# First full version of a fused gated-attention and ternary-FFN block in raw Bass, software-pipelined over eight token chunks with hand-placed semaphores

A Trainium2 kernel in raw Bass, reviewed for correctness before it was run.

## The reference

~~~python
import numpy as np
import jax
import jax.numpy as jnp
def _softmax(x, axis=-1):
    return jax.nn.softmax(x, axis=axis)
def _gelu(x):
    return jax.nn.gelu(x, approximate=True)
def _silu(x):
    return jax.nn.silu(x)
def _sigmoid(x):
    return jax.nn.sigmoid(x)
def _layernorm(x, axis=-1, eps=1e-05):
    m = jnp.mean(x, axis=axis, keepdims=True)
    v = jnp.var(x, axis=axis, keepdims=True)
    return (x - m) / jnp.sqrt(v + eps)
def _scatter_add(tgt, idx, src, axis=0):
    return tgt.at[idx].add(src)
def _segment_sum(src, seg, n):
    return jax.ops.segment_sum(src, seg, n)
kernel_name = 'mk_sandwich_d1_jaxref_r8_e66c07'
def setup_inputs(seed: int=0):
    np.random.seed(seed)
    _w = jnp.asarray
    def _L0_attn_setup():
        import math
        import jax, jax.numpy as jnp
        import numpy as np
        DIM = 128
        HID = 256
        QK = 128
        G = 32
        B, N = (4, 512)
        NUM_BUCKETS = 32
        MAX_DIST = 128
        def _rel_pos_bias(rel_emb, g, scale):
            pos = jnp.arange(g)
            rel = pos[None, :] - pos[:, None]
            n = -rel
            nb = NUM_BUCKETS // 2
            ret = (n < 0).astype(jnp.int32) * nb
            n = jnp.abs(n)
            max_exact = nb // 2
            is_small = n < max_exact
            val_large = max_exact + (jnp.log(jnp.maximum(n, 1).astype(jnp.float32) / max_exact) / math.log(MAX_DIST / max_exact) * (nb - max_exact)).astype(jnp.int32)
            val_large = jnp.minimum(val_large, nb - 1)
            bucket = ret + jnp.where(is_small, n, val_large)
            return rel_emb[bucket, 0] * scale
        def _layernorm(x, g, b, eps=1e-05):
            mu = jnp.mean(x, axis=-1, keepdims=True)
            var = jnp.mean((x - mu) ** 2, axis=-1, keepdims=True)
            return (x - mu) * jax.lax.rsqrt(var + eps) * g + b
        key = jax.random.key(seed)
        ks = jax.random.split(key, 8)
        return {'x': jax.random.normal(ks[0], (B, N, DIM), dtype=jnp.float32), 'ln_g': jnp.ones((DIM,), jnp.float32), 'ln_b': jnp.zeros((DIM,), jnp.float32), 'W_h': jax.random.normal(ks[1], (DIM, 2 * HID), jnp.float32) * 0.02, 'b_h': jnp.zeros((2 * HID,), jnp.float32), 'W_qk': jax.random.normal(ks[2], (DIM, QK), jnp.float32) * 0.02, 'b_qk': jnp.zeros((QK,), jnp.float32), 'os_gamma': jax.random.normal(ks[3], (4, QK), jnp.float32) * 0.02, 'os_beta': jnp.zeros((4, QK), jnp.float32), 'rel_emb': jax.random.normal(ks[4], (NUM_BUCKETS, 1), jnp.float32) * 0.02, 'W_out': jax.random.normal(ks[5], (HID, DIM), jnp.float32) * 0.02, 'b_out': jnp.zeros((DIM,), jnp.float32)}
    _L0_attn_in = _L0_attn_setup()
    def _L0_ffn_setup():
        import jax, jax.numpy as jnp
        import numpy as np
        D_IN, D_HID = (128, 512)
        def _ternary(key, shape):
            return jax.random.randint(key, shape, -1, 2).astype(jnp.float32)
        def _tlin(x, w, s):
            return jnp.einsum('bsi,oi->bso', x, w) * s
        key = jax.random.key(seed)
        ks = jax.random.split(key, 12)
        inv = lambda fan: 1.0 / np.sqrt(fan).astype(np.float32)
        return {'x': jax.random.normal(ks[0], (4, 256, D_IN), dtype=jnp.float32), 'w1_w': _ternary(ks[1], (D_HID, D_IN)), 'w1_s': jax.random.uniform(ks[2], (D_HID,), dtype=jnp.float32) * inv(D_IN), 'w2_w': _ternary(ks[3], (D_HID, D_IN)), 'w2_s': jax.random.uniform(ks[4], (D_HID,), dtype=jnp.float32) * inv(D_IN), 'h1_w': _ternary(ks[5], (D_HID, D_HID)), 'h1_s': jax.random.uniform(ks[6], (D_HID,), dtype=jnp.float32) * inv(D_HID), 'h2_w': _ternary(ks[7], (D_HID, D_HID)), 'h2_s': jax.random.uniform(ks[8], (D_HID,), dtype=jnp.float32) * inv(D_HID), 'w3_w': _ternary(ks[9], (D_IN, D_HID)), 'w3_s': jax.random.uniform(ks[10], (D_IN,), dtype=jnp.float32) * inv(D_HID)}
    _L0_ffn_in = _L0_ffn_setup()
    _d = {'L0_attn_x': _L0_attn_in['x'], 'L0_attn_ln_g': _L0_attn_in['ln_g'], 'L0_attn_ln_b': _L0_attn_in['ln_b'], 'L0_attn_W_h': _L0_attn_in['W_h'], 'L0_attn_b_h': _L0_attn_in['b_h'], 'L0_attn_W_qk': _L0_attn_in['W_qk'], 'L0_attn_b_qk': _L0_attn_in['b_qk'], 'L0_attn_os_gamma': _L0_attn_in['os_gamma'], 'L0_attn_os_beta': _L0_attn_in['os_beta'], 'L0_attn_rel_emb': _L0_attn_in['rel_emb'], 'L0_attn_W_out': _L0_attn_in['W_out'], 'L0_attn_b_out': _L0_attn_in['b_out'], 'L0_ffn_w1_w': _L0_ffn_in['w1_w'], 'L0_ffn_w1_s': _L0_ffn_in['w1_s'], 'L0_ffn_w2_w': _L0_ffn_in['w2_w'], 'L0_ffn_w2_s': _L0_ffn_in['w2_s'], 'L0_ffn_h1_w': _L0_ffn_in['h1_w'], 'L0_ffn_h1_s': _L0_ffn_in['h1_s'], 'L0_ffn_h2_w': _L0_ffn_in['h2_w'], 'L0_ffn_h2_s': _L0_ffn_in['h2_s'], 'L0_ffn_w3_w': _L0_ffn_in['w3_w'], 'L0_ffn_w3_s': _L0_ffn_in['w3_s']}
    _x0 = _d['L0_attn_x']
    _d['L0_attn_x'] = jax.random.normal(jax.random.fold_in(jax.random.key(seed), 1), (16, 256, 128), dtype=_x0.dtype)
    del _x0
    return _d
def reference(L0_attn_x, L0_attn_ln_g, L0_attn_ln_b, L0_attn_W_h, L0_attn_b_h, L0_attn_W_qk, L0_attn_b_qk, L0_attn_os_gamma, L0_attn_os_beta, L0_attn_rel_emb, L0_attn_W_out, L0_attn_b_out, L0_ffn_w1_w, L0_ffn_w1_s, L0_ffn_w2_w, L0_ffn_w2_s, L0_ffn_h1_w, L0_ffn_h1_s, L0_ffn_h2_w, L0_ffn_h2_s, L0_ffn_w3_w, L0_ffn_w3_s):
    def _L0_attn_ref(x, ln_g, ln_b, W_h, b_h, W_qk, b_qk, os_gamma, os_beta, rel_emb, W_out, b_out):
        import math
        import jax, jax.numpy as jnp
        import numpy as np
        DIM = 128
        HID = 256
        QK = 128
        G = 32
        B, N = (4, 512)
        NUM_BUCKETS = 32
        MAX_DIST = 128
        def _rel_pos_bias(rel_emb, g, scale):
            pos = jnp.arange(g)
            rel = pos[None, :] - pos[:, None]
            n = -rel
            nb = NUM_BUCKETS // 2
            ret = (n < 0).astype(jnp.int32) * nb
            n = jnp.abs(n)
            max_exact = nb // 2
            is_small = n < max_exact
            val_large = max_exact + (jnp.log(jnp.maximum(n, 1).astype(jnp.float32) / max_exact) / math.log(MAX_DIST / max_exact) * (nb - max_exact)).astype(jnp.int32)
            val_large = jnp.minimum(val_large, nb - 1)
            bucket = ret + jnp.where(is_small, n, val_large)
            return rel_emb[bucket, 0] * scale
        def _layernorm(x, g, b, eps=1e-05):
            mu = jnp.mean(x, axis=-1, keepdims=True)
            var = jnp.mean((x - mu) ** 2, axis=-1, keepdims=True)
            return (x - mu) * jax.lax.rsqrt(var + eps) * g + b
        b, n = (x.shape[0], x.shape[1])
        ng = n // G
        normed = _layernorm(x, ln_g, ln_b)
        hid = jax.nn.silu(normed @ W_h + b_h)
        v, gate = (hid[..., :HID], hid[..., HID:])
        qk = jax.nn.silu(normed @ W_qk + b_qk)
        heads = qk[..., None, :] * os_gamma + os_beta
        quad_q, lin_q, quad_k, lin_k = [heads[..., h, :] for h in range(4)]
        def grp(t):
            return t.reshape(b, ng, G, t.shape[-1])
        quad_q, quad_k, lin_q, lin_k, vg = map(grp, (quad_q, quad_k, lin_q, lin_k, v))
        sim = jnp.einsum('bgid,bgjd->bgij', quad_q, quad_k) / G
        sim = sim + _rel_pos_bias(rel_emb, G, QK ** 0.5)
        attn = jax.nn.relu(sim) ** 2
        quad_out = jnp.einsum('bgij,bgje->bgie', attn, vg)
        lin_kv = jnp.einsum('bgnd,bgne->bde', lin_k, vg) / n
        lin_out = jnp.einsum('bde,bgnd->bgne', lin_kv, lin_q)
        out = (quad_out + lin_out).reshape(b, n, HID)
        out = gate * out
        return out @ W_out + b_out + x
    def _L0_ffn_ref(x, w1_w, w1_s, w2_w, w2_s, h1_w, h1_s, h2_w, h2_s, w3_w, w3_s):
        import jax, jax.numpy as jnp
        import numpy as np
        D_IN, D_HID = (128, 512)
        def _ternary(key, shape):
            return jax.random.randint(key, shape, -1, 2).astype(jnp.float32)
        def _tlin(x, w, s):
            return jnp.einsum('bsi,oi->bso', x, w) * s
        h = jax.nn.silu(_tlin(x, w1_w, w1_s)) * _tlin(x, w2_w, w2_s)
        h = jax.nn.gelu(_tlin(h, h1_w, h1_s), approximate=False)
        h = jax.nn.gelu(_tlin(h, h2_w, h2_s), approximate=False)
        return _tlin(h, w3_w, w3_s)
    x = L0_attn_x
    x = x + _layernorm(_L0_attn_ref(_layernorm(x, axis=-1), L0_attn_ln_g, L0_attn_ln_b, L0_attn_W_h, L0_attn_b_h, L0_attn_W_qk, L0_attn_b_qk, L0_attn_os_gamma, L0_attn_os_beta, L0_attn_rel_emb, L0_attn_W_out, L0_attn_b_out), axis=-1)
    x = x + _layernorm(_L0_ffn_ref(_layernorm(x, axis=-1), L0_ffn_w1_w, L0_ffn_w1_s, L0_ffn_w2_w, L0_ffn_w2_s, L0_ffn_h1_w, L0_ffn_h1_s, L0_ffn_h2_w, L0_ffn_h2_s, L0_ffn_w3_w, L0_ffn_w3_s), axis=-1)
    return x
_drawn_inputs = setup_inputs
def setup_inputs(seed=0):
    import zlib
    import numpy as np
    out = dict(_drawn_inputs(seed))
    spreads = {'L0_attn_ln_g': (1.0, 0.6),
     'L0_attn_ln_b': (0.0, 0.8),
     'L0_attn_b_h': (0.0, 0.8),
     'L0_attn_b_qk': (0.0, 2.0),
     'L0_attn_os_beta': (0.0, 0.8),
     'L0_attn_b_out': (0.0, 0.8)}
    factors = {'L0_attn_W_h': 8.0,
     'L0_attn_W_qk': 8.0,
     'L0_attn_os_gamma': 8.0,
     'L0_attn_rel_emb': 8.0,
     'L0_attn_W_out': 8.0}
    for name, (base, spread) in spreads.items():
        noise = np.random.default_rng([zlib.crc32(name.encode()), seed]).standard_normal(out[name].shape)
        drawn = base * np.exp(spread * noise) if base else spread * noise
        out[name] = jnp.asarray(drawn.astype(out[name].dtype))
    for name, factor in factors.items():
        out[name] = (out[name] * factor).astype(out[name].dtype)
    return out
~~~

## The kernel

A first version; none has passed the check yet.

The kernel computes both sandwich layers (double layer norm, gated grouped attention, residual, then the gated FFN with two GELU layers, norm and residual) for 4096 tokens in chunks of 512. The attention of chunk i overlaps the FFN of chunk i-1 on all five engines, with explicit semaphores and all eight PSUM banks assigned by hand. Large products run as fp32r high/low splits to keep fp32 accuracy. The weight-low product is skipped by a run-time branch when the FFN weights are exact in fp32r. Layer-norm gain and bias are folded into the projection weights and biases, and large scratch buffers are aliased so that everything fits in SBUF.

~~~python
from contextlib import ExitStack
import numpy as np
import concourse.bass as bass
from concourse import mybir
P = 128
DIM = 128
HID = 256
FFN = 512
TOKENS = 4096
ROW = 256
GROUP = 32
CHUNK = 512
CHUNKS = TOKENS // CHUNK
TILES = CHUNK // P
ROWS = CHUNK // ROW
KF = FFN // P
KH = HID // P
BUCKETS = 32
MAX_DIST = 128
EPS = 1e-5
MASKED = -1e38
W1, W2, H1, H2, W3 = 0, FFN, 2 * FFN, 2 * FFN + KF * FFN, 2 * FFN + 2 * KF * FFN
FFN_COLS = W3 + KF * DIM
FFN_PIECES = [(W1, H1), (H1, H2), (H2, FFN_COLS)]
WV, WG, WQK, WOUT = 0, HID, 2 * HID, 2 * HID + DIM
ATT_COLS = WOUT + KH * DIM
C_LNG, C_LNB, C_BG, C_BQK, C_GAMMA, C_BETA = 0, 1, 2, 4, 5, 9
C_S1, C_S2, C_SH1, C_SH2, C_S3 = 13, 17, 21, 25, 29
VEC_COLS = 30
QUAD_Q, LIN_Q, QUAD_K, LIN_K = range(4)
F32 = mybir.dt.float32
F32R = mybir.dt.float32r
I32 = mybir.dt.int32
ALU = mybir.AluOpType
ACT = mybir.ActivationFunctionType
AX_X = mybir.AxisListType.X
def build(nc, x, att_w, ffn_w, vectors, bias_v, b_out, rel_emb, one_hot, identity, out):
    ctx = ExitStack()
    with ctx:
        def sb(name, shape, dt=F32):
            return ctx.enter_context(nc.sbuf_tensor(name, shape, dt))
        def sem(name):
            return ctx.enter_context(nc.semaphore(name))
        att = sb("att", [P, ATT_COLS])
        att_hi = sb("att_hi", [P, WOUT], F32R)
        att_lo = sb("att_lo", [P, WOUT], F32R)
        ffn = sb("ffn", [P, FFN_COLS])
        ffn_hi = sb("ffn_hi", [P, FFN_COLS], F32R)
        ffn_lo = sb("ffn_lo", [P, FFN_COLS], F32R)
        vec = sb("vec", [P, VEC_COLS])
        ident = sb("ident", [P, P])
        rel = sb("rel", [BUCKETS, 1])
        rel_bias = sb("rel_bias", [P, P])
        bout = sb("bout", [P, DIM])
        BR = GROUP + 1
        lnb_pair = sb("lnb_pair", [P, BR])
        bias_raw = sb("bias_raw", [BR, HID])
        bias_sum = sb("bias_sum", [BR, HID])
        bias_rnd = sb("bias_rnd", [BR, HID], F32R)
        bias_rows = sb("bias_rows", [BR, HID], F32R)
        ones_r = sb("ones_r", [BR, P], F32R)
        bias_gqk = sb("bias_gqk", [P, KH + 1])
        ones = sb("ones", [P, 1])
        minus_half = sb("minus_half", [P, 2 * TILES])
        lo_sums = sb("lo_sums", [P, len(FFN_PIECES)])
        lo_total = sb("lo_total", [1, 1])
        lo_flag = sb("lo_flag", [1, 1], I32)
        x_in = sb("x_in", [P, TILES, DIM])
        x_res = sb("x_res", [P, TILES, DIM])
        x_norm = sb("x_norm", [P, TILES, DIM])
        x_norm_b = sb("x_norm_b", [P, TILES, DIM])
        x_hat = sb("x_hat", [P, TILES, DIM])
        xt_hi = sb("xt_hi", [P, CHUNK], F32R)
        xt_lo = sb("xt_lo", [P, CHUNK], F32R)
        qk_t = sb("qk_t", [P, CHUNK])
        v_tok = sb("v_tok", [P, TILES, HID])
        gate_t = sb("gate_t", [P, KH, CHUNK])
        head_t = sb("head_t", [P, 4, CHUNK])
        lin_k = sb("lin_k", [P, TILES, DIM])
        lin_kv = sb("lin_kv", [P, ROWS, HID])
        sim_b = sb("sim_b", [P, TILES, P])
        attn = sb("attn", [P, TILES, P])
        gated_t = sb("gated_t", [P, KH, CHUNK])
        y_att = sb("y_att", [P, TILES, DIM])
        y_hat = sb("y_hat", [P, TILES, DIM])
        x1 = sb("x1", [P, TILES, DIM])
        x1_hat = sb("x1_hat", [P, TILES, DIM])
        x1_res = sb("x1_res", [P, TILES, DIM])
        x1t_hi = sb("x1t_hi", [P, CHUNK], F32R)
        x1t_lo = sb("x1t_lo", [P, CHUNK], F32R)
        silu_h0 = sb("silu_h0", [P, 2 * KF, CHUNK])
        silu_t, h0 = silu_h0[:, 0:KF, :], silu_h0[:, KF:2 * KF, :]
        hot = silu_h0[0:BUCKETS, :, :].rearrange("b m n -> b (m n)").rearrange("b (q k) -> b q k", k=P)
        h0_hi = sb("h0_hi", [P, KF, CHUNK], F32R)
        h0_lo = sb("h0_lo", [P, KF, CHUNK], F32R)
        gelu_t = sb("gelu_t", [P, KF, CHUNK])
        att_g = gelu_t[:, 0:2, :].rearrange("p m n -> p (m n)")[:, 0:WOUT]
        g1_hi = sb("g1_hi", [P, KF, CHUNK], F32R)
        g1_lo = sb("g1_lo", [P, KF, CHUNK], F32R)
        g2_hi, g2_lo = h0_hi, h0_lo
        z_t = sb("z_t", [P, CHUNK])
        z_hat = sb("z_hat", [P, TILES, DIM])
        y_out = sb("y_out", [P, TILES, DIM])
        bn = {n: sb(f"bn_{n}", [P, TILES, 6]) for n in ("x", "att", "x1", "ffn")}
        mv = {n: sb(f"mv_{n}", [P, TILES, 2]) for n in ("x", "att", "x1", "ffn")}
        arg = {n: sb(f"arg_{n}", [P, 2 * TILES]) for n in ("x", "att", "x1", "ffn")}
        rstd = {n: sb(f"rstd_{n}", [P, 2 * TILES]) for n in ("x", "att", "x1", "ffn")}
        bank = [ctx.enter_context(nc.psum_tensor(f"bank{b}", [P, CHUNK], F32)) for b in range(8)]
        B_LAST, B_V, B_KV, B_GATE, B_SIM, B_TURN, B_TOK = 0, (1, 2), 5, (4, 5), 4, 6, 7
        vec_in, att_in, x_loaded, res_loaded = sem("vec_in"), sem("att_in"), sem("x_loaded"), sem("res_loaded")
        rel_in, ident_in, bout_in, bias_in = sem("rel_in"), sem("ident_in"), sem("bout_in"), sem("bias_in")
        ffn_in = [sem(f"ffn_in{p}") for p in range(len(FFN_PIECES))]
        out_free = sem("out_free")
        waits_passed = sem("waits_passed")
        consts_set, att_scaled, att_rounded, att_split = (
            sem("consts_set"), sem("att_scaled"), sem("att_rounded"), sem("att_split"))
        lnb_set, bias_ps, bias_added, bias_split = sem("lnb_set"), sem("bias_ps"), sem("bias_added"), sem("bias_split")
        rel_ps, rel_set, gqk_set = sem("rel_ps"), sem("rel_set"), sem("gqk_set")
        ffn_rounded, ffn_split, lo_summed, lo_ps, lo_total_set, lo_flag_set = (
            sem("ffn_rounded"), sem("ffn_split"), sem("lo_summed"), sem("lo_ps"), sem("lo_total_set"),
            sem("lo_flag_set"))
        bn_done = {n: sem(f"bn_done_{n}") for n in bn}
        mv_done = {n: sem(f"mv_done_{n}") for n in bn}
        arg_done = {n: sem(f"arg_done_{n}") for n in bn}
        rstd_done = {n: sem(f"rstd_done_{n}") for n in bn}
        x_normed, x_hat_set, norm_b_set = sem("x_normed"), sem("x_hat_set"), sem("norm_b_set")
        xt_ps, xt_hi_set, xt_lo_set = sem("xt_ps"), sem("xt_hi_set"), sem("xt_lo_set")
        qk_ps, v_ps, gate_ps = sem("qk_ps"), sem("v_ps"), sem("gate_ps")
        qk_set, v_set, gate_set = sem("qk_set"), sem("v_set"), sem("gate_set")
        lin_k_head, quad_heads, lin_q_head = sem("lin_k_head"), sem("quad_heads"), sem("lin_q_head")
        lin_k_ps, lin_k_set, kv_ps, kv_set = sem("lin_k_ps"), sem("lin_k_set"), sem("kv_ps"), sem("kv_set")
        sim_ps, sim_biased, attn_set = sem("sim_ps"), sem("sim_biased"), sem("attn_set")
        mix_ps, gated_set = sem("mix_ps"), sem("gated_set")
        proj_ps, y_att_set, y_hat_set, x1_set, x1_hat_set = (
            sem("proj_ps"), sem("y_att_set"), sem("y_hat_set"), sem("x1_set"), sem("x1_hat_set"))
        x1_kept, x1t_ps, x1t_hi_set, x1t_lo_set = (
            sem("x1_kept"), sem("x1t_ps"), sem("x1t_hi_set"), sem("x1t_lo_set"))
        w1_ps, w2_ps, silu_set = sem("w1_ps"), sem("w2_ps"), sem("silu_set")
        h0_set, h0_hi_set, h0_lo_set = sem("h0_set"), sem("h0_hi_set"), sem("h0_lo_set")
        h1_ps, gelu1_set, g1_hi_set, g1_lo_set = sem("h1_ps"), sem("gelu1_set"), sem("g1_hi_set"), sem("g1_lo_set")
        h2_ps, gelu2_set, g2_hi_set, g2_lo_set = sem("h2_ps"), sem("gelu2_set"), sem("g2_hi_set"), sem("g2_lo_set")
        w3_ps, z_set, z_tok_ps, z_hat_set, out_ready = (
            sem("w3_ps"), sem("z_set"), sem("z_tok_ps"), sem("z_hat_set"), sem("out_ready"))
        x_chunks = x.rearrange("(c t p) d -> c p t d", p=P, t=TILES)
        out_chunks = out.rearrange("(c t p) d -> c p t d", p=P, t=TILES)
        def col(c, n=1):
            return vec[:, c:c + n]
        def cols(t):
            return slice(t * P, (t + 1) * P)
        def flat(buffer):
            return buffer[:, :, :].rearrange("p t d -> p (t d)")
        block = ctx.enter_context(nc.Block())
        @block.sync
        def _(sp):
            def load_x(i):
                if not (isinstance(i, int) and i == 0):
                    sp.wait_ge(x_hat_set, i)
                    sp.wait_ge(x_normed, i)
                sp.dma_start(x_in[:, :, :], x_chunks[i]).then_inc(x_loaded, 16)
            def load_residual(i):
                if not (isinstance(i, int) and i == 0):
                    sp.wait_ge(x1_set, i)
                sp.dma_start(x_res[:, :, :], x_chunks[i]).then_inc(res_loaded, 16)
            def store(f):
                sp.wait_ge(out_ready, f + 1)
                sp.dma_start(out_chunks[f], y_out[:, :, :]).then_inc(out_free, 16)
            sp.sem_inc(out_free, 16)
            load_x(0)
            sp.dma_start(vec[:, :], vectors).then_inc(vec_in, 16)
            sp.dma_start(ident[:, :], identity).then_inc(ident_in, 16)
            load_residual(0)
            for p, (a, b) in enumerate(FFN_PIECES):
                sp.dma_start(ffn[:, a:b], ffn_w[:, a:b]).then_inc(ffn_in[p], 16)
            load_x(1)
            load_residual(1)
            load_x(2)
            with sp.Fori(1, CHUNKS - 2) as i:
                load_residual(i + 1)
                store(i - 1)
                load_x(i + 2)
            load_residual(CHUNKS - 1)
            for f in range(CHUNKS - 3, CHUNKS):
                store(f)
            sp.wait_ge(out_free, 16 * (CHUNKS + 1))
        @block.tensor
        def _(pe):
            def turn_x_hat(i):
                pe.wait_ge(x_hat_set, i + 1)
                for t in range(TILES):
                    last = pe.transpose(bank[B_TURN][:, cols(t)], x_hat[:, t, :], ident[:, :])
                last.then_inc(xt_ps, 1)
            def project_qk(i):
                pe.wait_ge(xt_hi_set, i + 1)
                pe.wait_ge(xt_lo_set, i + 1)
                if not (isinstance(i, int) and i == 0):
                    pe.wait_ge(y_att_set, i)
                ps = bank[B_TOK][:, :]
                w = slice(WQK, WQK + DIM)
                pe.matmul(ps, att_hi[:, w], xt_hi[:, :], start=True, stop=False)
                pe.matmul(ps, att_hi[:, w], xt_lo[:, :], start=False, stop=False)
                pe.matmul(ps, att_lo[:, w], xt_hi[:, :], start=False, stop=True).then_inc(qk_ps, 1)
            def project_v_and_gate(i):
                w = slice(WV, WV + HID)
                for t in range(TILES):
                    ps = bank[B_V[t // 2]][:, (t % 2) * HID:(t % 2 + 1) * HID]
                    pe.matmul(ps, xt_hi[:, cols(t)], att_hi[:, w], start=True, stop=False)
                    pe.matmul(ps, xt_lo[:, cols(t)], att_hi[:, w], start=False, stop=False)
                    pe.matmul(ps, xt_hi[:, cols(t)], att_lo[:, w], start=False, stop=False)
                    last = pe.matmul(ps, ones_r[:, :], bias_rows[:, :], start=False, stop=True)
                    if t % 2:
                        last.then_inc(v_ps, 1)
                for k in range(KH):
                    ps = bank[B_GATE[k]][:, :]
                    w = slice(WG + k * P, WG + (k + 1) * P)
                    pe.matmul(ps, att_hi[:, w], xt_hi[:, :], start=True, stop=False)
                    pe.matmul(ps, att_hi[:, w], xt_lo[:, :], start=False, stop=False)
                    pe.matmul(ps, att_lo[:, w], xt_hi[:, :], start=False, stop=True).then_inc(gate_ps, 1)
            def keys_and_similarities(i):
                pe.wait_ge(quad_heads, i + 1)
                pe.wait_ge(gate_set, KH * i + KH)
                for t in range(TILES):
                    last = pe.matmul(bank[B_SIM][:, cols(t)], head_t[:, QUAD_K, cols(t)],
                                     head_t[:, QUAD_Q, cols(t)], start=True, stop=True)
                last.then_inc(sim_ps, 1)
                pe.wait_ge(lin_k_head, i + 1)
                if not (isinstance(i, int) and i == 0):
                    pe.wait_ge(x1t_lo_set, i)
                for t in range(TILES):
                    last = pe.transpose(bank[B_TURN][:, cols(t)], head_t[:, LIN_K, cols(t)], ident[:, :])
                last.then_inc(lin_k_ps, 1)
                pe.wait_ge(lin_k_set, i + 1)
                pe.wait_ge(v_set, 2 * i + 2)
                for r in range(ROWS):
                    for t in range(2):
                        last = pe.matmul(bank[B_KV][:, r * HID:(r + 1) * HID], lin_k[:, 2 * r + t, :],
                                         v_tok[:, 2 * r + t, :], start=(t == 0), stop=(t == 1))
                last.then_inc(kv_ps, 1)
            def mix(i):
                pe.wait_ge(kv_set, i + 1)
                pe.wait_ge(lin_q_head, i + 1)
                pe.wait_ge(attn_set, i + 1)
                for k in range(KH):
                    for r in range(ROWS):
                        pe.matmul(bank[B_GATE[k]][:, r * ROW:(r + 1) * ROW],
                                  lin_kv[:, r, k * P:(k + 1) * P],
                                  head_t[:, LIN_Q, r * ROW:(r + 1) * ROW], start=True, stop=False)
                        for t in (2 * r, 2 * r + 1):
                            last = pe.matmul(bank[B_GATE[k]][:, cols(t)], v_tok[:, t, k * P:(k + 1) * P],
                                             attn[:, t, :], start=False, stop=(t % 2 == 1))
                    last.then_inc(mix_ps, 1)
            def project_out(i):
                pe.wait_ge(gated_set, KH * i + KH)
                for t in range(TILES):
                    for k in range(KH):
                        last = pe.matmul(bank[B_TOK][:, cols(t)], gated_t[:, k, cols(t)],
                                         att[:, WOUT + k * DIM:WOUT + (k + 1) * DIM],
                                         start=(k == 0), stop=(k == KH - 1))
                last.then_inc(proj_ps, 1)
            def turn_x1_hat(i):
                pe.wait_ge(x1_hat_set, i + 1)
                for t in range(TILES):
                    last = pe.transpose(bank[B_TURN][:, cols(t)], x1_hat[:, t, :], ident[:, :])
                last.then_inc(x1t_ps, 1)
            def weigh(ps, at, hi, lo, start, stop, with_lo):
                w = slice(at, at + P)
                pe.matmul(ps, ffn_hi[:, w], hi, start=start, stop=False)
                if with_lo:
                    pe.matmul(ps, ffn_lo[:, w], hi, start=False, stop=False)
                return pe.matmul(ps, ffn_hi[:, w], lo, start=False, stop=stop)
            def gated_layer(f, with_lo):
                pe.wait_ge(x1t_hi_set, f + 1)
                pe.wait_ge(x1t_lo_set, f + 1)
                for m in range(KF):
                    for at, b, done in ((W1, 2 * m % 4, w1_ps), (W2, 2 * m % 4 + 1, w2_ps)):
                        if m >= 2 and at == W1:
                            pe.wait_ge(silu_set, KF * f + m - 1)
                        if m >= 2 and at == W2:
                            pe.wait_ge(h0_set, KF * f + m - 1)
                        weigh(bank[b][:, :], at + m * P, x1t_hi[:, :], x1t_lo[:, :], True, True,
                              with_lo).then_inc(done, 1)
            def first_hidden_layer(f, with_lo):
                pe.wait_ge(silu_set, KF * f + KF - 1)
                hidden_layer(f, H1, h0_hi, h0_lo, h0_hi_set, h0_lo_set, h1_ps, with_lo)
            def hidden_layer(f, at, hi, lo, hi_set, lo_set, done, with_lo):
                for m in range(KF):
                    for k in range(KF):
                        if m == 0:
                            pe.wait_ge(hi_set, KF * f + k + 1)
                            pe.wait_ge(lo_set, KF * f + k + 1)
                        last = weigh(bank[m][:, :], at + k * FFN + m * P, hi[:, k, :], lo[:, k, :],
                                     k == 0, k == KF - 1, with_lo)
                    last.then_inc(done, 1)
            def last_layer(f, blocks, with_lo):
                for k in blocks:
                    pe.wait_ge(g2_hi_set, KF * f + k + 1)
                    pe.wait_ge(g2_lo_set, KF * f + k + 1)
                    last = weigh(bank[B_LAST][:, :], W3 + k * DIM, g2_hi[:, k, :], g2_lo[:, k, :],
                                 k == 0, k == KF - 1, with_lo)
                if KF - 1 in blocks:
                    last.then_inc(w3_ps, 1)
            def turn_z(f, i):
                pe.wait_ge(z_set, f + 1)
                if i is None:
                    pe.wait_ge(y_att_set, CHUNKS)
                else:
                    pe.wait_ge(qk_set, i + 2)
                for t in range(TILES):
                    last = pe.transpose(bank[B_TOK][:, cols(t)], z_t[:, cols(t)], ident[:, :])
                last.then_inc(z_tok_ps, 1)
            pe.wait_ge(rel_in, 32)
            for n in range(GROUP):
                last = pe.matmul(bank[3][:, n:n + 1], hot[:, n, :], rel[:, :], start=True, stop=True)
            last.then_inc(rel_ps, 1)
            pe.wait_ge(att_in, 16)
            pe.wait_ge(lnb_set, 1)
            pe.matmul(bank[0][0:BR, 0:HID], lnb_pair[:, :], att[:, WV:WV + HID],
                      start=True, stop=True).then_inc(bias_ps, 1)
            for k in range(KH + 1):
                last = pe.matmul(bank[2][:, k:k + 1], att[:, WG + k * P:WG + (k + 1) * P],
                                 col(C_LNB), start=True, stop=True)
            last.then_inc(bias_ps, 1)
            pe.wait_ge(ident_in, 16)
            turn_x_hat(0)
            pe.wait_ge(att_split, 1)
            project_qk(0)
            pe.wait_ge(bias_split, 1)
            pe.wait_ge(gqk_set, 1)
            project_v_and_gate(0)
            keys_and_similarities(0)
            mix(0)
            project_out(0)
            turn_x_hat(1)
            project_qk(1)
            project_v_and_gate(1)
            pe.wait_ge(lo_summed, len(FFN_PIECES))
            pe.matmul(bank[0][0:1, 0:len(FFN_PIECES)], ones[:, :], lo_sums[:, :],
                      start=True, stop=True).then_inc(lo_ps, 1)
            turn_x1_hat(0)
            def steps(with_lo):
                def ffn_and_attention(i, ahead):
                    keys_and_similarities(i)
                    gated_layer(i - 1, with_lo)
                    mix(i)
                    first_hidden_layer(i - 1, with_lo)
                    project_out(i)
                    if ahead:
                        turn_x_hat(i + 1)
                    hidden_layer(i - 1, H2, g1_hi, g1_lo, g1_hi_set, g1_lo_set, h2_ps, with_lo)
                    last_layer(i - 1, range(KF - 1), with_lo)
                    if ahead:
                        project_qk(i + 1)
                    last_layer(i - 1, [KF - 1], with_lo)
                    if ahead:
                        project_v_and_gate(i + 1)
                    turn_z(i - 1, i if ahead else None)
                    turn_x1_hat(i)
                with pe.Fori(1, CHUNKS - 1) as i:
                    ffn_and_attention(i, True)
                ffn_and_attention(CHUNKS - 1, False)
                f = CHUNKS - 1
                gated_layer(f, with_lo)
                first_hidden_layer(f, with_lo)
                hidden_layer(f, H2, g1_hi, g1_lo, g1_hi_set, g1_lo_set, h2_ps, with_lo)
                last_layer(f, range(KF), with_lo)
                turn_z(f, None)
            pe.wait_ge(lo_flag_set, 1)
            has_lo = pe.value_load(lo_flag[0:1, 0:1], min_val=0, max_val=1)
            with pe.If(has_lo):
                steps(True)
            with pe.Else():
                steps(False)
        @block.scalar
        def _(act):
            def activations(i):
                act.wait_ge(qk_ps, i + 1)
                act.activation(qk_t[:, :], bank[B_TOK][:, :], ACT.Silu,
                               bias=bias_gqk[:, KH:KH + 1]).then_inc(qk_set, 1)
            def activations_v_gate(i):
                for n in range(2):
                    act.wait_ge(v_ps, 2 * i + n + 1)
                    act.activation(v_tok[:, 2 * n:2 * n + 2, :].rearrange("p t d -> p (t d)"),
                                   bank[B_V[n]][:, :], ACT.Silu).then_inc(v_set, 1)
                for k in range(KH):
                    act.wait_ge(gate_ps, KH * i + k + 1)
                    act.activation(gate_t[:, k, :], bank[B_GATE[k]][:, :], ACT.Silu,
                                   bias=bias_gqk[:, k:k + 1]).then_inc(gate_set, 1)
            def round_x_hat(i):
                act.wait_ge(xt_ps, i + 1)
                act.copy(xt_hi[:, :], bank[B_TURN][:, :]).then_inc(xt_hi_set, 1)
            def keys(i):
                act.wait_ge(lin_k_ps, i + 1)
                act.copy(flat(lin_k), bank[B_TURN][:, :]).then_inc(lin_k_set, 1)
                act.wait_ge(kv_ps, i + 1)
                act.mul(flat(lin_kv), bank[B_KV][:, :], 1.0 / ROW).then_inc(kv_set, 1)
            def round_x1_hat(i):
                act.wait_ge(x1t_ps, i + 1)
                act.copy(x1t_hi[:, :], bank[B_TURN][:, :]).then_inc(x1t_hi_set, 1)
            def silu_w1(f):
                for m in range(KF):
                    act.wait_ge(w1_ps, KF * f + m + 1)
                    act.activation(silu_t[:, m, :], bank[2 * m % 4][:, :], ACT.Silu,
                                   scale=col(C_S1 + m)).then_inc(silu_set, 1)
            def gelus(f, ps_done, scale, hi, gelu_set, hi_set):
                for m in range(KF):
                    act.wait_ge(ps_done, KF * f + m + 1)
                    act.activation(gelu_t[:, m, :], bank[m][:, :], ACT.Gelu,
                                   scale=col(scale + m)).then_inc(gelu_set, 1)
                    act.activation(hi[:, m, :], bank[m][:, :], ACT.Gelu,
                                   scale=col(scale + m)).then_inc(hi_set, 1)
            def scale_z(f):
                act.wait_ge(w3_ps, f + 1)
                act.mul(z_t[:, :], bank[B_LAST][:, :], col(C_S3)).then_inc(z_set, 1)
            for name in ("att",):
                act.dma_start(att[:, :], att_w).then_inc(att_in, 16)
            act.dma_start(hot[:, :, :], one_hot).then_inc(rel_in, 16)
            act.dma_start(rel[:, :], rel_emb).then_inc(rel_in, 16)
            act.wait_ge(consts_set, 1)
            for row in (0, GROUP):
                act.dma_start(bias_raw[row:row + 1, :], bias_v).then_inc(bias_in, 16)
            act.dma_start(bout[:, :], b_out.partition_broadcast(P)).then_inc(bout_in, 16)
            act.wait_ge(att_scaled, 1)
            act.copy(att_hi[:, :], att_g).then_inc(att_rounded, 1)
            round_x_hat(0)
            act.wait_ge(gqk_set, 1)
            activations(0)
            activations_v_gate(0)
            keys(0)
            for p, (a, b) in enumerate(FFN_PIECES):
                act.wait_ge(ffn_in[p], 16)
                act.copy(ffn_hi[:, a:b], ffn[:, a:b]).then_inc(ffn_rounded, 1)
                if p == 0:
                    round_x_hat(1)
                    activations(1)
                    activations_v_gate(1)
            for p, (a, b) in enumerate(FFN_PIECES):
                act.wait_ge(ffn_split, p + 1)
                act.activation(ffn[:, a:b], ffn_lo[:, a:b].bitcast(F32), ACT.Abs,
                               accum_out=lo_sums[:, p:p + 1]).then_inc(lo_summed, 1)
            round_x1_hat(0)
            def step(i, ahead):
                keys(i)
                silu_w1(i - 1)
                gelus(i - 1, h1_ps, C_SH1, g1_hi, gelu1_set, g1_hi_set)
                if ahead:
                    round_x_hat(i + 1)
                gelus(i - 1, h2_ps, C_SH2, g2_hi, gelu2_set, g2_hi_set)
                if ahead:
                    activations(i + 1)
                scale_z(i - 1)
                if ahead:
                    activations_v_gate(i + 1)
                round_x1_hat(i)
            with act.Fori(1, CHUNKS - 1) as i:
                step(i, True)
            step(CHUNKS - 1, False)
            f = CHUNKS - 1
            silu_w1(f)
            gelus(f, h1_ps, C_SH1, g1_hi, gelu1_set, g1_hi_set)
            gelus(f, h2_ps, C_SH2, g2_hi, gelu2_set, g2_hi_set)
            scale_z(f)
        @block.vector
        def _(dve):
            def statistics(name, i, tile_of):
                for t in range(TILES):
                    last = dve.bn_stats(bn[name][:, t, :], tile_of(t))
                last.then_inc(bn_done[name], 1)
                dve.wait_ge(bn_done[name], i + 1)
                dve.sem_inc(waits_passed, 1)
                for t in range(TILES):
                    last = dve.bn_aggr(mv[name][:, t, :], bn[name][:, t, :])
                last.then_inc(mv_done[name], 1)
            def normalize(name, to, tile_of, done, root=0):
                for t in range(TILES):
                    last = dve.tensor_scalar(to[:, t, :], tile_of(t), mv[name][:, t, 0:1],
                                             rstd[name][:, root + t:root + t + 1],
                                             ALU.subtract, ALU.mult)
                last.then_inc(done, 1)
            def of(buffer):
                return lambda t: buffer[:, t, :]
            def of_bank(b):
                return lambda t: bank[b][:, cols(t)]
            def x_statistics(i):
                dve.wait_ge(x_loaded, 16 * i + 16)
                statistics("x", i, of(x_in))
            def x_normalize(i):
                dve.wait_ge(rstd_done["x"], i + 1)
                if not (isinstance(i, int) and i == 0):
                    dve.wait_ge(norm_b_set, i)
                normalize("x", x_hat, of(x_in), x_hat_set, root=TILES)
                normalize("x", x_norm, of(x_in), x_normed)
            def low_x_hat(i):
                dve.wait_ge(xt_hi_set, i + 1)
                dve.tensor_tensor(xt_lo[:, :], bank[B_TURN][:, :], xt_hi[:, :].bitcast(F32),
                                  ALU.subtract).then_inc(xt_lo_set, 1)
            def heads(i):
                dve.wait_ge(qk_set, i + 1)
                for h, done in ((LIN_K, lin_k_head), (QUAD_K, None), (QUAD_Q, quad_heads)):
                    last = dve.tensor_scalar(head_t[:, h, :], qk_t[:, :], col(C_GAMMA + h),
                                             col(C_BETA + h), ALU.mult, ALU.add)
                    if done is not None:
                        last.then_inc(done, 1)
            def attention(i):
                dve.wait_ge(sim_ps, i + 1)
                dve.scalar_tensor_tensor(sim_b[:, :, :], bank[B_SIM][:, :].rearrange("p (t q) -> p t q", q=P),
                                         1.0 / GROUP, rel_bias[:, :].unsqueeze(1).broadcast_to([P, TILES, P]),
                                         ALU.mult, ALU.add).then_inc(sim_biased, 1)
                dve.wait_ge(sim_biased, i + 1)
                dve.scalar_tensor_tensor(flat(attn), flat(sim_b), 0.0, flat(sim_b),
                                         ALU.max, ALU.mult).then_inc(attn_set, 1)
            def gate_mix(i):
                for k in range(KH):
                    dve.wait_ge(mix_ps, KH * i + k + 1)
                    dve.tensor_tensor(gated_t[:, k, :], bank[B_GATE[k]][:, :], gate_t[:, k, :],
                                      ALU.mult).then_inc(gated_set, 1)
            def add_x_norm(i):
                dve.wait_ge(proj_ps, i + 1)
                dve.wait_ge(norm_b_set, i + 1)
                dve.tensor_tensor(flat(y_att), bank[B_TOK][:, :], flat(x_norm_b),
                                  ALU.add).then_inc(y_att_set, 1)
                dve.wait_ge(y_att_set, i + 1)
                statistics("att", i, of(y_att))
            def make_x1(i):
                dve.wait_ge(rstd_done["att"], i + 1)
                normalize("att", y_hat, of(y_att), y_hat_set)
                dve.wait_ge(y_hat_set, i + 1)
                dve.wait_ge(res_loaded, 16 * i + 16)
                if not (isinstance(i, int) and i == 0):
                    dve.wait_ge(x1_kept, i)
                dve.tensor_tensor(flat(x1), flat(y_hat), flat(x_res), ALU.add).then_inc(x1_set, 1)
            def x1_statistics(i):
                dve.wait_ge(x1_set, i + 1)
                statistics("x1", i, of(x1))
            def x1_normalize(i):
                dve.wait_ge(rstd_done["x1"], i + 1)
                normalize("x1", x1_hat, of(x1), x1_hat_set)
            def low_x1_hat(i):
                dve.wait_ge(x1t_hi_set, i + 1)
                dve.tensor_tensor(x1t_lo[:, :], bank[B_TURN][:, :], x1t_hi[:, :].bitcast(F32),
                                  ALU.subtract).then_inc(x1t_lo_set, 1)
            def gated_layer(f):
                def product(m):
                    dve.wait_ge(silu_set, KF * f + m + 1)
                    dve.wait_ge(w2_ps, KF * f + m + 1)
                    dve.scalar_tensor_tensor(h0[:, m, :], bank[2 * m % 4 + 1][:, :], col(C_S2 + m),
                                             silu_t[:, m, :], ALU.mult, ALU.mult).then_inc(h0_set, 1)
                def low(m):
                    dve.wait_ge(h0_hi_set, KF * f + m + 1)
                    dve.tensor_tensor(h0_lo[:, m, :], h0[:, m, :], h0_hi[:, m, :].bitcast(F32),
                                      ALU.subtract).then_inc(h0_lo_set, 1)
                product(0)
                for m in range(1, KF):
                    product(m)
                    low(m - 1)
                low(KF - 1)
            def low_gelu(f, m, hi, lo, hi_set, lo_set):
                dve.wait_ge(hi_set, KF * f + m + 1)
                dve.tensor_tensor(lo[:, m, :], gelu_t[:, m, :], hi[:, m, :].bitcast(F32),
                                  ALU.subtract).then_inc(lo_set, 1)
            def z_statistics(f):
                dve.wait_ge(z_tok_ps, f + 1)
                statistics("ffn", f, of_bank(B_TOK))
            def make_out(f):
                dve.wait_ge(rstd_done["ffn"], f + 1)
                normalize("ffn", z_hat, of_bank(B_TOK), z_hat_set)
                dve.wait_ge(z_hat_set, f + 1)
                dve.wait_ge(out_free, 16 * f + 16)
                dve.tensor_tensor(flat(y_out), flat(z_hat), flat(x1_res), ALU.add).then_inc(out_ready, 1)
            dve.memset(minus_half[:, :], -0.5)
            dve.memset(ones[:, :], 1.0)
            dve.memset(ones_r[:, :].bitcast(F32), 1.0)
            dve.memset(lnb_pair[:, :], 0.0)
            dve.memset(rel_bias[:, :], MASKED)
            dve.memset(bias_raw[:, :], 0.0).then_inc(consts_set, 1)
            x_statistics(0)
            dve.wait_ge(consts_set, 1)
            dve.wait_ge(vec_in, 16)
            for c in (0, GROUP):
                last = dve.tensor_copy(lnb_pair[:, c:c + 1], col(C_LNB))
            last.then_inc(lnb_set, 1)
            dve.wait_ge(att_in, 16)
            dve.tensor_scalar(att_g, att[:, 0:WOUT], col(C_LNG), None, ALU.mult).then_inc(att_scaled, 1)
            x_normalize(0)
            dve.wait_ge(att_rounded, 1)
            dve.tensor_tensor(att_lo[:, :], att_g, att_hi[:, :].bitcast(F32),
                              ALU.subtract).then_inc(att_split, 1)
            low_x_hat(0)
            dve.wait_ge(bias_ps, 2)
            dve.tensor_tensor(bias_gqk[:, :], bank[2][:, 0:KH + 1], col(C_BG, KH + 1), ALU.add).then_inc(gqk_set, 1)
            dve.wait_ge(bias_in, 32)
            dve.tensor_tensor(bias_sum[:, :], bank[0][0:BR, 0:HID], bias_raw[:, :], ALU.add).then_inc(bias_added, 1)
            dve.wait_ge(bias_added, 1)
            dve.tensor_copy(bias_rnd[:, :], bias_sum[:, :])
            dve.tensor_copy(bias_rows[:, :], bias_sum[:, :]).then_inc(bias_added, 1)
            dve.wait_ge(bias_added, 2)
            dve.tensor_tensor(bias_rows[GROUP:BR, :], bias_sum[GROUP:BR, :],
                              bias_rnd[GROUP:BR, :].bitcast(F32), ALU.subtract).then_inc(bias_split, 1)
            dve.wait_ge(rel_ps, 1)
            for g in range(P // GROUP):
                s = slice(g * GROUP, (g + 1) * GROUP)
                last = dve.tensor_scalar(rel_bias[s, s], bank[3][s, 0:GROUP], float(DIM) ** 0.5, None, ALU.mult)
            last.then_inc(rel_set, 1)
            heads(0)
            dve.wait_ge(rel_set, 1)
            attention(0)
            gate_mix(0)
            x_statistics(1)
            x_normalize(1)
            add_x_norm(0)
            low_x_hat(1)
            make_x1(0)
            x1_statistics(0)
            heads(1)
            x1_normalize(0)
            for p, (a, b) in enumerate(FFN_PIECES):
                dve.wait_ge(ffn_rounded, p + 1)
                dve.tensor_tensor(ffn_lo[:, a:b], ffn[:, a:b], ffn_hi[:, a:b].bitcast(F32),
                                  ALU.subtract).then_inc(ffn_split, 1)
            dve.wait_ge(lo_ps, 1)
            dve.reduce_sum(lo_total[:, :], bank[0][0:1, 0:len(FFN_PIECES)], AX_X).then_inc(lo_total_set, 1)
            dve.wait_ge(lo_total_set, 1)
            dve.tensor_scalar(lo_flag[:, :], lo_total[:, :], 0.0, None, ALU.is_gt).then_inc(lo_flag_set, 1)
            low_x1_hat(0)
            def step(i, ahead):
                f = i - 1
                attention(i)
                gated_layer(f)
                gate_mix(i)
                if ahead:
                    x_statistics(i + 1)
                low_gelu(f, 0, g1_hi, g1_lo, g1_hi_set, g1_lo_set)
                if ahead:
                    x_normalize(i + 1)
                for m in range(1, KF):
                    low_gelu(f, m, g1_hi, g1_lo, g1_hi_set, g1_lo_set)
                add_x_norm(i)
                if ahead:
                    low_x_hat(i + 1)
                low_gelu(f, 0, g2_hi, g2_lo, g2_hi_set, g2_lo_set)
                make_x1(i)
                low_gelu(f, 1, g2_hi, g2_lo, g2_hi_set, g2_lo_set)
                x1_statistics(i)
                low_gelu(f, 2, g2_hi, g2_lo, g2_hi_set, g2_lo_set)
                x1_normalize(i)
                low_gelu(f, 3, g2_hi, g2_lo, g2_hi_set, g2_lo_set)
                if ahead:
                    heads(i + 1)
                z_statistics(f)
                low_x1_hat(i)
                make_out(f)
            with dve.Fori(1, CHUNKS - 1) as i:
                step(i, True)
            step(CHUNKS - 1, False)
            f = CHUNKS - 1
            gated_layer(f)
            for hi, lo, hi_set, lo_set in ((g1_hi, g1_lo, g1_hi_set, g1_lo_set),
                                           (g2_hi, g2_lo, g2_hi_set, g2_lo_set)):
                for m in range(KF):
                    low_gelu(f, m, hi, lo, hi_set, lo_set)
            z_statistics(f)
            make_out(f)
        @block.gpsimd
        def _(pool):
            def after(semaphore, value):
                pool.wait_ge(semaphore, value)
                pool.sem_inc(waits_passed, 1)
            def root(name, i, twice=False):
                after(mv_done[name], i + 1)
                last = pool.tensor_scalar(arg[name][:, 0:TILES], mv[name][:, :, 1], 1.0, EPS,
                                          ALU.mult, ALU.add)
                n = TILES
                if twice:
                    last = pool.tensor_scalar(arg[name][:, TILES:2 * TILES], mv[name][:, :, 1], 1.0 + EPS,
                                              EPS * EPS, ALU.mult, ALU.add)
                    n = 2 * TILES
                last.then_inc(arg_done[name], 1)
                pool.wait_ge(arg_done[name], i + 1)
                pool.tensor_tensor(rstd[name][:, 0:n], arg[name][:, 0:n], minus_half[:, 0:n],
                                   ALU.pow).then_inc(rstd_done[name], 1)
            def add_b_out(i):
                pool.wait_ge(x_normed, i + 1)
                if not (isinstance(i, int) and i == 0):
                    pool.wait_ge(y_att_set, i)
                pool.tensor_tensor(x_norm_b[:, :, :], x_norm[:, :, :],
                                   bout[:, :].unsqueeze(1).broadcast_to([P, TILES, DIM]),
                                   ALU.add).then_inc(norm_b_set, 1)
            def lin_q(i):
                after(qk_set, i + 1)
                pool.tensor_scalar(head_t[:, LIN_Q, :], qk_t[:, :], col(C_GAMMA + LIN_Q),
                                   col(C_BETA + LIN_Q), ALU.mult, ALU.add).then_inc(lin_q_head, 1)
            def round_h0(f):
                for m in range(KF):
                    after(h0_set, KF * f + m + 1)
                    pool.tensor_scalar(h0_hi[:, m, :], h0[:, m, :], 1.0, 0.0,
                                       ALU.mult, ALU.add).then_inc(h0_hi_set, 1)
            def keep_x1(f):
                after(x1_set, f + 1)
                pool.tensor_scalar(flat(x1_res), flat(x1), 1.0, 0.0, ALU.mult, ALU.add).then_inc(x1_kept, 1)
            pool.wait_ge(consts_set, 1)
            root("x", 0, twice=True)
            pool.wait_ge(bout_in, 16)
            add_b_out(0)
            pool.wait_ge(vec_in, 16)
            lin_q(0)
            root("x", 1, twice=True)
            root("att", 0)
            add_b_out(1)
            root("x1", 0)
            lin_q(1)
            def step(i, ahead):
                round_h0(i - 1)
                keep_x1(i - 1)
                if ahead:
                    root("x", i + 1, twice=True)
                root("att", i)
                if ahead:
                    add_b_out(i + 1)
                root("x1", i)
                if ahead:
                    lin_q(i + 1)
                root("ffn", i - 1)
            with pool.Fori(1, CHUNKS - 1) as i:
                step(i, True)
            step(CHUNKS - 1, False)
            round_h0(CHUNKS - 1)
            keep_x1(CHUNKS - 1)
            root("ffn", CHUNKS - 1)
def _bucket_table():
    pos = np.arange(GROUP)
    n = -(pos[None, :] - pos[:, None])
    nb = BUCKETS // 2
    ret = (n < 0).astype(np.int32) * nb
    n = np.abs(n)
    exact = nb // 2
    ratio = np.log(np.maximum(n, 1).astype(np.float32) / np.float32(exact)) / np.float32(np.log(MAX_DIST / exact))
    large = exact + (ratio * np.float32(nb - exact)).astype(np.int32)
    return ret + np.where(n < exact, n, np.minimum(large, nb - 1))
def _one_hot():
    hot = _bucket_table()[None, :, :] == np.arange(BUCKETS)[:, None, None]
    return np.tile(hot, (1, 1, P // GROUP)).astype(np.float32)
def _blocks(w):
    o, n = w.shape
    return w.T.reshape(n // P, P, o).transpose(1, 0, 2).reshape(P, -1)
def _columns(v):
    return v.reshape(-1, P).T
def kernel(**inputs):
    import concourse.bacc as _bacc
    from concourse.bass_utils import run_bass_kernel_spmd as _run
    a = {k.removeprefix("L0_"): np.asarray(v) for k, v in inputs.items()}
    w_h, b_h = a["attn_W_h"], a["attn_b_h"]
    w_out = a["attn_W_out"].reshape(KH, P, DIM).transpose(1, 0, 2).reshape(P, -1)
    layout = {
        "x": a["attn_x"].reshape(TOKENS, DIM),
        "att_w": np.concatenate([w_h, a["attn_W_qk"], w_out], axis=1),
        "ffn_w": np.concatenate([_blocks(a[f"ffn_{n}_w"]) for n in ("w1", "w2", "h1", "h2", "w3")], axis=1),
        "vectors": np.concatenate(
            [_columns(v) for v in (a["attn_ln_g"], a["attn_ln_b"], b_h[HID:], a["attn_b_qk"],
                                   a["attn_os_gamma"], a["attn_os_beta"], a["ffn_w1_s"], a["ffn_w2_s"],
                                   a["ffn_h1_s"], a["ffn_h2_s"], a["ffn_w3_s"])], axis=1),
        "bias_v": b_h[:HID].reshape(1, HID),
        "b_out": a["attn_b_out"].reshape(1, DIM),
        "rel_emb": a["attn_rel_emb"],
        "one_hot": _one_hot(),
        "identity": np.eye(P, dtype=np.float32),
    }
    nc = _bacc.Bacc("TRN2", target_bir_lowering=False, num_devices=1)
    arrays, args = {}, []
    for name, v in layout.items():
        v = np.ascontiguousarray(v)
        arrays[f"in_{name}"] = v
        args.append(nc.dram_tensor(f"in_{name}", v.shape, F32, kind="ExternalInput").ap())
    out = nc.dram_tensor("out_x", (TOKENS, DIM), F32, kind="ExternalOutput").ap()
    build(nc, *args, out)
    r = _run(nc, [arrays], core_ids=[0])
    return r.results[0]["out_x"].reshape(inputs["L0_attn_x"].shape)
~~~

## The check

The check is the build for the chip, then a run in the instruction-level simulator with its race detector on. The run must end, and the outputs must be finite and agree with the reference within bounds. The ways it can end:

A. it passes
B. a data race: two accesses to the same memory (SBUF, PSUM or DRAM) that nothing orders, a PSUM bank conflict among them
C. a semaphore race: a wait that different increments can meet, or an increment or clear that is not ordered with a wait and can change what the wait sees
D. deadlock or hang: instructions wait on each other for ever, whether the build finds the cycle, the simulator stops, or the run times out
E. NaN or inf turns up in an output or on the way
F. wrong values: finite, but they differ from the reference by more than the check allows
G. a read of memory that was never written or still holds another tile's data, or an access out of bounds
H. the build refuses the kernel: no space, an operand or instruction that the hardware rules do not allow, or a check of the builder such as low-precision accumulation
I. the chip stops the program with an error

## The review, before the run

**PSUM banks, by reuse**
- Bank 6 (turns): `keys_and_similarities` waits `x1t_lo_set`, `turn_x_hat(i+1)` follows `lin_k_set`, and `turn_x1_hat(i)` follows project_qk's `xt_hi_set`/`xt_lo_set`. ACT and DVE read it in turn, because `low_x_hat` waits `xt_hi_set`. Safe.
- Bank 7: project_out(i) waits `gated_set`, which DVE raises after make_out(i-2) in its own order. project_qk(i+1) waits `y_att_set`. turn_z waits `qk_set, i + 2`, or `y_att_set` 8 at the end. The last turn_z(7) follows make_out(6) through `g2_lo_set` and `z_set`. Safe.
- Banks 4/5: gate, sim/KV and mix are separated by `gate_set`, `attn_set`, `kv_set` and `gated_set`. Safe.
- Banks 0–3: m=2 and m=3 wait `silu_set`/`h0_set` at KF*f+m-1. H1 waits `silu_set` 4f+3 before bank 0. H2 and W3 wait the matching hi semaphore. V(i+1) in banks 1/2 follows `g2_hi_set` 4f+4. Safe.
- Open groups: in `mix`, the second row's start clears the bank's bits only after row 0 is complete. The W3 group left open in bank 0 is interleaved only with bank 7.

**Aliases**
- `hot` over `silu_h0`: PE's reads precede `w1_ps`/`w2_ps`, which gate the writers.
- `att_g` over `gelu_t`: `att_split` reaches ACT through PE long before the first GELU.
- `g2_*` over `h0_*`: the H1 reads precede `h2_ps`. The next round_h0 waits `h0_set`, which comes after `w2_ps` and so after last_layer.

**SBUF reuse across engines**
- `x1_res`: keep_x1(i-1) runs after round_h0(i-1), whose `h0_set` lies after make_out(i-2). make_x1(i) waits `x1_kept` before make_out(i-1) reads. At the tail, `rstd_done["ffn"]` covers keep_x1(7) by Pool order.
- `x_norm`, `x_norm_b`, `x_in`, `x_res` and `y_out` are guarded by `norm_b_set`, `y_att_set`, `x_hat_set`+`x_normed`, `x1_set` and `out_free`.
- Same-engine read-after-write is fenced: `bn_done`, `sim_biased`, `y_hat_set`, `z_hat_set`, `arg_done`, `bias_added`.
- `gelu_t` is read under `hi_set` alone, which ACT raises on the following instruction. That relies on in-order completion, as every `last.then_inc` does.

**Counts and progress**
- `x_loaded`, `res_loaded` and `out_free` never have two DMAs in flight. `rel_in` and `bias_in` share two DMAs but wait for the full 32. `out_free` ends at 16·9 = 144. `waits_passed` has two writers and no waiter.
- Prologue, steps 1–6, step 7 and tail were followed in all five programs. SP issues load_x(3) after store(0), and DVE needs it only in step 2. No cycle was found.

**Space**
- SBUF comes to about 206.4 KB per partition. The Trainium skill's SBUF page gives roughly 208 KiB (212,992 B) usable, so it fits narrowly. PSUM is exactly eight banks.

**Layout and numerics**
- `twice` gives v(1+eps)+eps², which is LN of LN.
- Sim is [key, query], and `hot[:, n, :]` yields bias[query n, key], so the layouts agree. Bucket boundary n=16 gives exactly 0.25·8.
- Masked entries become max(-1e38,0)·(-1e38) = -0, which is finite.
- The value bias is summed from rows 0 (high) and 32 (low) with zeros between. All 33 rows are initialised.
- 1/ROW matches n=256. The vector columns total 30. GELU and weight block indices match `_blocks`.
- Each DVE instruction has at most one PSUM tensor input, and its SBUF inputs start at equal partitions (`bias_sum[GROUP:BR]` with `bias_rnd[GROUP:BR]`). Pool touches no PSUM.

**Least trust**
- `dve.memset(ones_r[:, :].bitcast(F32), 1.0)` deserves the least trust. It is the only fp32r matmul operand not written as fp32r, and a verifier that demands rounded producers would refuse it. The value 1.0 itself is exact.
- Next come `b_out.partition_broadcast(P)` on a [1,128] source, Pool `pow`, and `pe.If(has_lo)` around hardware loops with many register-valued waits.

Chances: A 0.61, B 0.09, C 0.03, D 0.04, E 0.02, F 0.05, G 0.03, H 0.12, I 0.01.

Forecast: A.

## The result

The version passed the check.

## Why

The check passed. No earlier try and no run with a part left out is shown, so the slips below are traced in the code and not run.

**Bank 0 between the gated layer and the first hidden layer.** The SiLU for m=2 reads bank 0, since `2 * m % 4` is 0. H1 writes bank 0 first, and its first product needs only h0 block 0, which does not imply that SiLU 2 is done. `pe.wait_ge(silu_set, KF * f + KF - 1)` supplies that order: 4f+3 counts SiLU 2. Without this wait, TensorE could write the bank while ScalarE reads it. Banks 1 to 3 need no extra wait, because the m=0 pass waits for all four `h0_hi_set` and `h0_lo_set` counts.

**Bank 6.** The head and gate signals for chunk i+1 come before `low_x1_hat(i)` and `round_x1_hat(i)` in the DVE and ACT programs, so they do not protect it. `pe.wait_ge(x1t_lo_set, i)` in `keys_and_similarities` does. Without it, the LIN_K transposes could overwrite the transposed x1_hat in that bank while it is still being read.

**Bank 7.** `project_out(i)` has no wait that names make_out. It is safe because `gated_set` for chunk i is raised by `gate_mix(i)`, which follows `make_out(i-2)` in DVE order. Moving make_out behind the next gate_mix would remove that order.

**Accumulation in `mix`.** A start clears the written-bits of the whole bank on the 32-partition quadrants its output touches, here all four. Each row finishes its linear product and both attention products before the next row starts. If both linear products came first, the second start would clear row 0's bits. The attention products of row 0 would then overwrite the linear part, as the Trainium skill states under "PSUM — Partial Sum Buffer".

**Aliases.** `g2_hi, g2_lo = h0_hi, h0_lo` holds because every H1 read precedes `h2_ps`. The next `round_h0` depends on `w2_ps`, which comes after `last_layer`.

**FFN weights on the PE.** PE never waits on `ffn_rounded` or `ffn_split`. `lo_summed` at 3 covers both, because ACT waits for `ffn_split` before each sum.

**Output.** `sp.sem_inc(out_free, 16)` plus eight stores gives 144, which matches the last wait, `16 * (CHUNKS + 1)`.

**Numbers.** The double norm uses v(1+eps)+eps². Key-major similarities agree with the one-hot layout. The value bias enters through rows 0 and 32, with zeros between. The pass also shows that the build takes the bitcast memset of `ones_r`. Declared SBUF is 206,404 bytes per partition.

**Not settled.**
- Both arms of `pe.If(has_lo)` are built, but the FFN weights here are -1, 0 and 1. If fp32r keeps these exactly, the low part is zero and only `steps(False)` runs, so `steps(True)` is not run. By the code, the arms differ only in one extra matmul inside `weigh`; waits and increments are the same.
- Several waits look doubled. `x1_kept` in make_x1 is also implied by `rstd_done["att"]` through Pool order. The pass does not show which of two is needed.
- The error margin against the reference is not shown.

## On a chip

The Trainium skill, under "ScalarE: Activation LUTs", says that activation functions are piecewise cubics with per-function error budgets. Nothing shown settles Pool `pow` on a chip, or the places that rest on one engine finishing in order, such as `gelu_t` guarded only by `hi_set`.

## The review in hindsight

The forecast was right. The deciding step was the bank-by-bank walk with counts: `silu_set`/`h0_set` at KF*f+m-1, H1's wait at 4f+3, and bank 7 closed through DVE order where PE has no named wait. It also worked out the SBUF total of about 206.4 KB and the `out_free` total of 144, so the two quick routes to a refusal or a hang were settled with numbers.

The place it trusted least, the `ones_r` memset through a bitcast, was built without objection.

There is one real gap. It listed `pe.If(has_lo)` as doubtful but did not ask which arm the inputs select. The reference draws the FFN weights with `randint(key, shape, -1, 2)`, so the low parts should be zero and the extra-matmul arm should stay idle. That would have separated "built" from "run", and a comparison of the arms would have shown that they signal identically.

## What to carry to other kernels

When PSUM banks are shared by hand across phases, take each write that starts a new use of a bank and name the last reader of that bank on each engine. Then check that some wait before the write counts each of these readers; a wait on the operands may not. Where no wait names the reader, find the engine order that stands in for it, since moving one call can remove it. Where a run-time branch chooses between code paths, work out from the input generator which arm a check runs, and compare the signals of the other arm by reading.
